# A change to a kernel

A Trainium2 kernel in raw Bass. Each change is traced through the code before it is run; then its result is given, and at the end why.

## The inputs

From the reference program:

~~~python
kernel_name = 'mk_decoder_preln_d4_seqx_r8_21dc7b'
~~~

The reference program's inputs, by name, type and shape:

~~~text
x: float32 [2, 512, 128]
ctx_768: float32 [2, 77, 96]
mask_BxS2_bf1: bool [2, 77]
mask_BxS2_bk0: bool [2, 77]
L0_attn_c_attn_kernel: float32 [384, 128]
L0_attn_c_attn_bias: float32 [384]
L0_attn_c_proj_kernel: float32 [128, 128]
L0_attn_c_proj_bias: float32 [128]
L0_xattn_g_norm: float32 [128]
L0_xattn_null_kv: float32 [2, 64]
L0_xattn_Wq: float32 [128, 1024]
L0_xattn_Wkv: float32 [96, 2048]
L0_xattn_Wout: float32 [1024, 128]
L0_xattn_g_out: float32 [128]
L0_ffn_Wr: float32 [128, 8]
L0_ffn_br: float32 [8]
L0_ffn_W1: float32 [8, 128, 512]
L0_ffn_b1: float32 [8, 512]
L0_ffn_W2: float32 [8, 512, 128]
L0_ffn_b2: float32 [8, 128]
L1_attn_Wq: float32 [128, 16, 64]
L1_attn_Wkv_down: float32 [128, 32]
L1_attn_Wk_up: float32 [32, 16, 64]
L1_attn_Wv_up: float32 [32, 16, 64]
L1_attn_Wout: float32 [16, 64, 128]
L1_xattn_ln_x_g: float32 [96]
L1_xattn_ln_x_b: float32 [96]
L1_xattn_ln_l_g: float32 [128]
L1_xattn_ln_l_b: float32 [128]
L1_xattn_qn_g: float32 [64]
L1_xattn_kn_g: float32 [64]
L1_xattn_Wq: float32 [128, 128]
L1_xattn_Wkv: float32 [256, 96]
L1_xattn_Wlkv: float32 [256, 128]
L1_xattn_Wo: float32 [128, 128]
L1_xattn_bo: float32 [128]
L1_ffn_w_gate: int32 [384, 128]
L1_ffn_w_up: int32 [384, 128]
L1_ffn_w_down: int32 [128, 384]
L2_attn_w_qkv: float32 [384, 128]
L2_attn_w_proj: float32 [128, 128]
L2_attn_b_proj: float32 [128]
L2_xattn_Wq: float32 [128, 128]
L2_xattn_bq: float32 [128]
L2_xattn_Wk: float32 [96, 128]
L2_xattn_bk: float32 [128]
L2_xattn_Wv: float32 [96, 128]
L2_xattn_bv: float32 [128]
L2_xattn_Wo: float32 [128, 128]
L2_xattn_bo: float32 [128]
L2_ffn_norm_weight: float32 [128]
L2_ffn_router_weight: float32 [16, 128]
L2_ffn_router_bias: float32 [16]
L2_ffn_fc1_weight: float32 [16, 512, 128]
L2_ffn_fc1_bias: float32 [16, 512]
L2_ffn_fc2_weight: float32 [16, 128, 512]
L2_ffn_fc2_bias: float32 [16, 128]
L3_attn_conv_w: float32 [128, 4]
L3_attn_Wq: float32 [128, 64]
L3_attn_Wkg: float32 [128, 64]
L3_attn_Wv: float32 [128, 128]
L3_attn_Wg: float32 [128, 128]
L3_attn_bg: float32 [128]
L3_attn_Wout: float32 [128, 128]
L3_attn_aug_balance: float32 [64]
L3_xattn_w_q: float32 [128, 128]
L3_xattn_b_q: float32 [128]
L3_xattn_w_k: float32 [96, 128]
L3_xattn_b_k: float32 [128]
L3_xattn_w_v: float32 [96, 128]
L3_xattn_b_v: float32 [128]
L3_xattn_w_o: float32 [128, 128]
L3_xattn_b_o: float32 [128]
L3_ffn_Wq: float32 [16, 128, 64]
L3_ffn_Wk: float32 [16, 128, 64]
L3_ffn_Wv: float32 [16, 8, 128, 64]
L3_ffn_Wo: float32 [16, 8, 64, 128]
L3_ffn_Wsel_v: float32 [16, 8, 128]
L3_ffn_Wsel_o: float32 [16, 8, 128]
L3_ffn_ln1_g: float32 [128]
L3_ffn_ln1_b: float32 [128]
L3_ffn_ln2_g: float32 [128]
L3_ffn_ln2_b: float32 [128]
L3_ffn_W1: float32 [128, 512]
L3_ffn_b1: float32 [512]
L3_ffn_W2: float32 [512, 128]
L3_ffn_b2: float32 [128]
~~~

## The kernel

This version passes the check below. Parts that the changes do not touch are left out, as marked.

~~~python
from contextlib import ExitStack
import numpy as np
import concourse.bass as bass
import concourse.mybir as mybir
from concourse.alu_op_type import AluOpType as ALU
ACT = mybir.ActivationFunctionType
AX = mybir.AxisListType
F32 = mybir.dt.float32
BF16 = mybir.dt.bfloat16
I32 = mybir.dt.int32
U8 = mybir.dt.uint8
U32 = mybir.dt.uint32
P = 128
B, S = 2, 512
T = B * S
NT = T // P
NQ = S // P
SC, DC = 77, 96
H = 16
BIG = 3.0e38
# ... lines 21 to 36 left out
        self.before_scores, self.after = before_scores or {}, after or {}
# ... lines 38 to 47 left out
        self.eng, self.sem, self.n = eng, sem, 0
    def done(self, instruction):
        instruction.then_inc(self.sem, 1)
        self.n = self.n + 1
        self.eng.wait_ge(self.sem, self.n)
def item(m, name, bank, times=1):
    m.items[name] = (bank, m.used[bank])
    m.used[bank] += times
def fill(m, pe, name, k=0):
    bank, base = m.items[name]
    wait(pe, m.emptied[bank], base + k)
    return m.ps[bank]
def filled(m, name):
    return m.filled[m.items[name][0]]
def read(m, eng, name, k=0):
    bank, base = m.items[name]
    eng.wait_ge(m.filled[bank], base + k + 1)
    return m.ps[bank]
def emptied(m, name):
    return m.emptied[m.items[name][0]]
def copied(m, eng, name, k=0):
    bank, base = m.items[name]
    eng.wait_ge(m.emptied[bank], base + k + 1)
EPS = 1e-5
def half_moments(nc, dve, m, tile, j, twice=False):
    tiles = range(4 * j, 4 * j + 4)
    for t in tiles:
        last = nc.vector.bn_stats(m.stats[:, t, :], tile(t))
    m.dve.done(last)
    for t in tiles:
        last = nc.vector.bn_aggr(m.moments[:, t, :], m.stats[:, t, :])
    m.dve.done(last)
    half = slice(4 * j, 4 * j + 4)
# ... lines 81 to 100 left out
        last = nc.vector.scalar_tensor_tensor(m.xn[:, t, :], tile(t), m.moments[:, t, 0:1], gain, ALU.subtract, ALU.mult)
# ... lines 102 to 105 left out
        last = nc.vector.scalar_tensor_tensor(dst(t), m.xn[:, t, :], m.rstd[:, t:t + 1], added(t), ALU.mult, ALU.add)
# ... lines 107 to 109 left out
        half = slice(4 * j, 4 * j + 4)
# ... lines 111 to 113 left out
IDLE_BANK = 3
def keep_busy(nc, m, n, bank=IDLE_BANK):
    for _ in range(n):
        nc.tensor.matmul(m.ps[bank][:, 0:P], m.ident[:, :], m.ident[:, :], start=True, stop=True, skip_group_check=True)
# ... lines 118 to 127 left out
        bank = fill(m, pe, f"{name}{j}")
# ... lines 129 to 133 left out
        bank = read(m, act, f"{name}{j}")
# ... lines 135 to 142 left out
def attend_tensor(nc, pe, m, a, before=None):
# ... lines 144 to 175 left out
def attend_vector(nc, dve, m, a, before=None):
# ... lines 177 to 193 left out
def attend_scalar(nc, act, m, a, before=None):
# ... lines 195 to 216 left out
GROUP = 4
SETS = B * NQ * GROUP
T_BANKS, O_BANK = (4, 5, 6), 7
class Quad:
    def __init__(self, name, sets0, turns0, group_sets, project_ahead=False):
        self.name, self.sets0, self.group_sets, self.project_ahead = name, sets0, group_sets, project_ahead
        self.turn, self.share, self.ahead = {}, {}, {}
        at = list(turns0)
# ... lines 225 to 237 left out
    def ends_group(self, n):
        return 0 <= n < SETS and (n + 1) % self.group_sets == 0
    def projects(self, i):
        return self.project_ahead and (i + 3) % NQ == 0 and i + 3 < SETS
    def all_taken(self, eng, m, n):
        for bank in range(len(T_BANKS)):
# ... lines 244 to 249 left out
    bank, uses, _ = use
    wait(pe, m.quad_taken[bank], uses)
    return m.ps[T_BANKS[bank]]
def turn_filled(eng, m, use):
    bank, _, count = use
    eng.wait_ge(m.quad_turned, count + 1)
    return m.ps[T_BANKS[bank]]
def quad_scores(nc, pe, m, a, n, heads, q, k, q_ready):
    b, j, qt = quad_set(n)
    q_ready(pe, b, j, qt)
    wait(pe, m.quad_exp, GROUP * (a.sets0 + n) - (GROUP - 1 - heads[1] if n else 0))
# ... lines 261 to 266 left out
def quad_tensor(nc, pe, m, a, q, k, values, q_ready, v_ready, project):
    quad_scores(nc, pe, m, a, 0, (0, 1), q, k, q_ready)
    for i in range(SETS + 2):
# ... lines 270 to 272 left out
        if 0 <= n < SETS:
            for kt in range(n % NQ + 1):
                bank = turn_bank(pe, m, a.turn[n, kt])
                for g in range(GROUP):
                    if kt == 0:
                        pe.wait_ge(m.quad_exp, GROUP * (a.sets0 + n) + g + 1)
# ... lines 279 to 284 left out
        if 0 <= n < SETS:
# ... lines 286 to 297 left out
            if a.ends_group(n):
                nc.tensor.matmul(m.ps[O_BANK][:, 0:P], m.zeros[:, :], m.ident[:, :], start=False, stop=True,
                                 skip_group_check=True).then_inc(filled(m, f"{a.name}o{group}"), 1)
# ... lines 301 to 309 left out
def quad_take(copy, eng, m, a, n, kt):
    wait(eng, m.quad_values, a.sets0 + n - 1)
    bank = turn_filled(eng, m, a.turn[n, kt])
    copy(m.quad_pt[:, n % 2, kt, :], bank).then_inc(m.quad_taken[a.turn[n, kt][0]], 1)
def quad_scalar(nc, act, m, a, sum_column, take_output, take_ahead):
    def copy(out, in_):
        return nc.scalar.activation(out, in_, ACT.Copy)
    for i in range(SETS + 3):
        n = i - 1
        taken = [kt for kt in range(n % NQ + 1) if kt % 2 == 1] if 0 <= n < SETS else []
        if i < SETS:
# ... lines 321 to 324 left out
            for g in range(GROUP):
                act.wait_ge(m.quad_negmax, GROUP * (a.sets0 + i) + g + 1)
                nc.scalar.activation(m.quad_p[:, i % 2, g, 0:keys], m.ps[g][:, 0:keys], ACT.Exp,
                                     bias=m.quad_max[:, i % 2, g:g + 1],
# ... lines 329 to 342 stand in the diff
        one = shares(group)
        pool.wait_ge(m.quad_inverted, first + group + 1)
        heads = one.shape[2]
        nc.gpsimd.tensor_copy(m.quad_wide[:, group % 2, :, :].rearrange("p t (h o) -> p t h o", h=heads),
                              one.rearrange("p t (h o) -> p t h o", o=1).broadcast_to([P, NQ, heads, P // heads])).then_inc(
            m.quad_spread, 1)
        bank, uses, _ = a.share[group]
# ... lines 350 to 353 left out
def quad_vector(nc, dve, m, a, invert, before=None):
    def maxima(n, heads):
        keys = (n % NQ + 1) * P
        for g in heads:
            dve.wait_ge(m.quad_scores, GROUP * (a.sets0 + n) + g + 1)
            nc.vector.tensor_reduce(m.quad_max[:, n % 2, g:g + 1], m.ps[g][:, 0:keys], AX.X, ALU.max,
                                    negate=True).then_inc(m.quad_negmax, 1)
    maxima(0, (0, 1))
    for i in range(SETS + 3):
# ... lines 363 to 378 stand in the diff
        if i + 1 < SETS:
            maxima(i + 1, (0, 1))
def l0_attn_tensor(nc, pe, m):
    w, a = m.w["l0a"], m.quad["l0a"]
# ... lines 383 to 387 left out
    pe.wait_ge(m.consts_cast, 2)
# ... lines 389 to 403 left out
    own = lambda g: slice(32 * g, 32 * g + 32)
# ... lines 405 to 411 left out
def complete(nc, pe, m, name):
    for j in range(2):
        nc.tensor.matmul(m.ps[6 + j][:, 0:P], m.zeros[:, :], m.ident[:, :], start=False, stop=True,
                         skip_group_check=True).then_inc(filled(m, f"{name}{j}"), 1)
def tokens_tensor(nc, pe, m, name, x_t, w):
    for j in range(2):
        bank = fill(m, pe, f"{name}{j}")
# ... lines 419 to 430 left out
        bank = read(m, dve, f"{name}{j}")
        last = nc.vector.tensor_tensor(x[:, 4 * j:4 * j + 4, :], x[:, 4 * j:4 * j + 4, :],
                                       bank[:, :].rearrange("p (t d) -> p t d", d=P), ALU.add)
# ... lines 434 to 437 left out
def l0_attn_scalar(nc, act, m):
# ... lines 439 to 441 left out
    for name, dst, bias in (("l0q", m.q_t, w["bq"]), ("l0k", m.k_t, w["bk"])):
        for j in range(2):
            bank = read(m, act, f"{name}{j}")
            nc.scalar.activation(dst[:, j * S:(j + 1) * S], bank[:, :], ACT.Identity,
                                 bias=bias).then_inc(emptied(m, f"{name}{j}"), 1)
    def take_output(b):
        bank = read(m, act, f"l0ao{b}")
        nc.scalar.activation(m.o_t[:, b * S:(b + 1) * S], bank[:, :], ACT.Copy).then_inc(emptied(m, f"l0ao{b}"), 1)
    quad_scalar(nc, act, m, a, lambda g, b, j, qt: m.quad_sum[:, b, qt, 4 * g + j:4 * g + j + 1], take_output, None)
def l0_attn_vector(nc, dve, m):
# ... lines 452 to 457 left out
    def head_queries(j):
        nc.vector.tensor_scalar(m.head_qs[:, j, :], m.q_t[:, :], m.rows4[:, j:j + 1], None, ALU.mult).then_inc(m.head_q, 1)
    head_queries(0)
    for j in range(2):
        bank = read(m, dve, f"l0v{j}")
# ... lines 463 to 480 left out
XP_BUFFERS = 4
def cross_units():
    return [(b, half, qt) for b in range(B) for half in range(2) for qt in range(NQ)]
def cross_tensor(nc, pe, m, a):
    nk, units = a.nk, cross_units()
    for k in range(XSTEPS + 3 + NQ):
        if k < XSTEPS:
            b, half, qt = units[k]
            wait(pe, m.negmax_ready, a.s0 + k - 1)
            a.scores([m.ps[2 * (k % 2) + e] for e in range(2)], b, half, qt).then_inc(m.scores_ready, 1)
# ... lines 491 to 493 left out
        if 0 <= j < XSTEPS:
            b, half, qt = units[j]
# ... lines 496 to 502 left out
        if j >= 0:
            b, half, i = units[j]
# ... lines 505 to 507 left out
def cross_vector(nc, dve, m, a):
# ... lines 509 to 512 left out
    for k in range(XSTEPS + lag):
        if k < XSTEPS:
# ... lines 515 to 518 left out
            largest = m.xmax[:, k % 2, :].rearrange("p (g h) -> p g h", g=2)
            if a.clip:
                m.dve.done(nc.vector.tensor_scalar(to, scores, a.clip, -a.clip, ALU.min, ALU.max))
                wait(dve, m.negmax_ready, a.s0 + k - 1)
                nc.vector.tensor_reduce(largest, to, AX.X, ALU.max).then_inc(m.xmax_ready, 1)
            else:
                m.dve.done(nc.vector.tensor_reduce(largest, scores, AX.X, ALU.max))
                nc.vector.tensor_tensor(to, scores, spread(m.xmax[:, k % 2, :]), ALU.subtract).then_inc(m.negmax_ready, 1)
# ... lines 527 to 534 left out
def cross_scalar(nc, act, m, a, units=cross_units()):
    nk = a.nk
    for k in range(XSTEPS + 2):
# ... lines 538 to 542 left out
        if j >= 0:
            b, half, qt = units[j]
# ... lines 545 to 552 left out
def cross_gpsimd(nc, pool, m, a):
    nk = a.nk
    heads = lambda k: m.xp[:, k % XP_BUFFERS, 0:8 * nk].rearrange("p (h k) -> p h k", k=nk)
    each = lambda ap: ap.rearrange("p (h o) -> p h o", o=1).broadcast_to([P, 8, nk])
# ... lines 557 to 567 left out
        bank = fill(m, pe, f"{name}{j}")
# ... lines 569 to 575 left out
        bank = fill(m, pe, f"{turn}{j}")
# ... lines 577 to 580 left out
def copy_out_scalar(nc, act, m, name, dst, scale=1.0, bias=0.0):
    for j in range(2):
        bank = read(m, act, f"{name}{j}")
        nc.scalar.activation(dst[:, j * S:(j + 1) * S], bank[:, :], ACT.Identity, scale=scale,
                             bias=bias).then_inc(emptied(m, f"{name}{j}"), 1)
# ... lines 586 to 594 left out
        bank = fill(m, pe, f"l0xk{g}")
# ... lines 596 to 599 left out
        bank = fill(m, pe, f"l0xv{n}")
# ... lines 601 to 607 left out
        bank = fill(m, pe, f"l0xq{n}")
# ... lines 609 to 628 left out
        bank = fill(m, pe, name)
# ... lines 630 to 647 left out
        bank = read(m, act, f"l0xk{g}")
# ... lines 649 to 652 left out
        bank = read(m, act, f"l0xv{n}")
# ... lines 654 to 656 left out
        bank = read(m, act, f"l0xq{2 * g}")
# ... lines 658 to 661 left out
        b, half, i = cross_units()[n]
        bank = read(m, act, f"l0xo{n}")
# ... lines 664 to 685 left out
        bank = read(m, dve, f"l0xq{2 * g + 1}")
# ... lines 687 to 701 left out
def over_tiles(row, tiles=NT):
# ... lines 703 to 742 left out
    bank = fill(m, pe, "l0fr")
    for t in range(NT):
        last = nc.tensor.matmul(bank[:, t * E0:(t + 1) * E0], m.xn_t[:, t * P:(t + 1) * P], w["wr"], start=True, stop=True)
# ... lines 746 to 749 left out
        bank = fill(m, pe, f"l0fg{j}")
# ... lines 751 to 756 left out
        bank = fill(m, pe, f"l0fy{j}")
# ... lines 758 to 789 left out
        bank = read(m, act, f"l0fg{j}")
# ... lines 791 to 809 left out
    bank = read(m, dve, "l0fr")
# ... lines 811 to 856 left out
    bank = fill(m, pe, "l1aa0")
    for h in range(H):
        last = nc.tensor.matmul(bank[:, h * LATENT:(h + 1) * LATENT], w["wq"][0:64, h * P:(h + 1) * P],
                                w["wk_up"][0:64, h * LATENT:(h + 1) * LATENT], start=True, stop=True)
    last.then_inc(filled(m, "l1aa0"), 1)
    bank = fill(m, pe, "l1aw0")
    for h in range(H):
        r, g = divmod(h, GROUP)
        last = nc.tensor.matmul(bank[32 * g:32 * g + 32, r * P:(r + 1) * P], w["wv_up"][0:64, h * LATENT:(h + 1) * LATENT],
                                w["wo"][0:64, h * P:(h + 1) * P], start=True, stop=True, skip_group_check=True)
# ... lines 867 to 871 left out
        bank = fill(m, pe, f"l1al{j}")
        nc.tensor.matmul(bank[:, :], w["down"], m.xn_t[:, j * S:(j + 1) * S], start=True,
                         stop=True).then_inc(filled(m, f"l1al{j}"), 1)
    bank = fill(m, pe, "l1at0")
    for t in range(NT):
        last = nc.tensor.matmul(bank[:, t * LATENT:(t + 1) * LATENT], m.xn_t[:, t * P:(t + 1) * P], w["down"][:, 0:LATENT],
                                start=True, stop=True)
# ... lines 879 to 891 left out
    own = lambda g: slice(32 * g, 32 * g + 32)
# ... lines 893 to 903 left out
    bank = read(m, act, "l1aa0")
    nc.scalar.activation(m.lat_q, bank, ACT.Copy, scale=64 ** -0.5).then_inc(emptied(m, "l1aa0"), 1)
    bank = read(m, act, "l1aw0")
# ... lines 907 to 909 left out
        bank = read(m, act, f"l1al{j}")
        nc.scalar.activation(m.latent_t[:, j * S:(j + 1) * S], bank, ACT.Copy).then_inc(emptied(m, f"l1al{j}"), 1)
    bank = read(m, act, "l1aq0")
# ... lines 913 to 915 left out
        bank = read(m, act, f"l1ao{group}")
        nc.scalar.activation(m.wide[:, r, b * S:(b + 1) * S], bank, ACT.Copy).then_inc(emptied(m, f"l1ao{group}"), 1)
    def take_ahead(group):
        b, r = divmod(group, GROUP)
        bank = turn_filled(act, m, a.ahead[group])
        nc.scalar.activation(m.latent_q[:, r, b * S:(b + 1) * S], bank, ACT.Copy).then_inc(
            m.quad_taken[a.ahead[group][0]], 1)
# ... lines 923 to 927 left out
    bank = read(m, dve, "l1at0")
    nc.vector.tensor_copy(m.v[:, :, 0:LATENT], bank[:, 0:NT * LATENT].rearrange("p (t c) -> p t c", c=LATENT)).then_inc(
        emptied(m, "l1at0"), 1)
    def invert(group):
        b, r = divmod(group, GROUP)
        return nc.vector.reciprocal(m.quad_share[:, b, :, 4 * r:4 * r + 4], m.quad_sum[:, b, :, 4 * r:4 * r + 4])
# ... lines 934 to 959 left out
    bank = fill(m, pe, "l1xc0")
    for b in range(B):
        last = nc.tensor.transpose(bank[0:DC, b * SC:(b + 1) * SC], m.context[:, b, :], m.ident[0:SC, 0:SC])
# ... lines 963 to 965 left out
        bank = fill(m, pe, f"l1xd{b}")
# ... lines 967 to 970 left out
    for name, src in (("l1xqt", m.q_tok), ("l1xkt", m.k_tok)):
# ... lines 972 to 976 left out
    bank = fill(m, pe, "l1xct0")
    for b in range(B):
        last = nc.tensor.transpose(bank[:, b * SC:(b + 1) * SC], m.context_kv[0:SC, b, 0:P], m.ident[0:SC, 0:SC])
# ... lines 980 to 1032 left out
    bank = read(m, act, "l1xc0")
    nc.scalar.activation(m.context_norm_t[0:DC, :], bank[0:DC, 0:B * SC], ACT.Copy).then_inc(emptied(m, "l1xc0"), 1)
    for b in range(B):
        bank = read(m, act, f"l1xd{b}")
# ... lines 1037 to 1040 left out
        bank = read(m, act, f"l1xqt{j}")
# ... lines 1042 to 1044 left out
        bank = read(m, act, f"l1xkt{j}")
# ... lines 1046 to 1050 left out
    bank = read(m, act, "l1xct0")
    for h in range(2):
        own = slice(64 * h, 64 * h + 64)
        last = nc.scalar.activation(m.pair_k[own, 1, h, 0:B * SC], bank[own, 0:B * SC], ACT.Copy, scale=w["kn_g"][own, :])
# ... lines 1055 to 1080 left out
        last = nc.vector.bn_stats(m.stats[0:SC, b, :], m.context[:, b, :])
    d.done(last)
    for b in range(B):
        last = nc.vector.bn_aggr(m.moments[0:SC, b, :], m.stats[0:SC, b, :])
# ... lines 1085 to 1089 left out
        last = nc.vector.tensor_scalar(m.context[:, b, :], m.context[:, b, :], m.moments[0:SC, b, 0:1], m.rstd[0:SC, b:b + 1],
                                       ALU.subtract, ALU.mult)
    d.done(last)
    each = lambda row: row[0:SC, :].rearrange("p (o d) -> p o d", o=1).broadcast_to([SC, B, DC])
# ... lines 1094 to 1096 left out
    heads = lambda ap: ap.rearrange("p t (h d) -> p (t h) d", d=64)
    for name, src, at in (("l1xq", m.q_tok, 0), ("l1xk", m.k_tok, 2 * NT)):
# ... lines 1099 to 1207 left out
        bank = fill(m, pe, f"l2ao{b}") if qt == 0 else m.ps[6 + b]
# ... lines 1209 to 1227 left out
        bank = read(m, act, f"l2av{j}")
# ... lines 1229 to 1251 left out
def narrow_cross(stage, clip=None):
# ... lines 1253 to 1256 left out
    def tensor(nc, pe, m):
# ... lines 1258 to 1278 left out
        own = lambda g: slice(32 * g, 32 * g + 32)
        for k in range(XSTEPS + 5):
            if k < XSTEPS:
                b, half, qt = units[k]
# ... lines 1283 to 1303 left out
            if n >= 0 and n % 2 == 1:
# ... lines 1305 to 1309 left out
                for j in range(GROUP):
                    for g in range(GROUP):
                        last = nc.tensor.matmul(bank[own(g), qt * P:(qt + 1) * P], m.values_own[0:SC, b, g, j, :],
                                                m.xpt[0:SC, g // 2, g % 2 * GROUP + j, qt * P:(qt + 1) * P],
                                                start=qt == 0 and j == 0, stop=qt == NQ - 1 and j == GROUP - 1,
                                                skip_group_check=True)
                last.then_inc(m.pv_done if qt < NQ - 1 else filled(m, f"{stage}o{b}"), 1)
        if clip:
# ... lines 1318 to 1321 left out
            nc.tensor.transpose(bank[0:1, P:2 * P], m.number[:, 0:1], m.ident[:, :]).then_inc(filled(m, f"{stage}g0"), 1)
# ... lines 1323 to 1328 left out
    def scalar(nc, act, m):
# ... lines 1330 to 1332 left out
        nc.scalar.activation(m.context_k[:, :], bank[:, 0:B * SC], ACT.Identity,
                             bias=w["bk"]).then_inc(emptied(m, f"{stage}k0"), 1)
        turn_scalar(nc, act, m, f"{stage}n")
        for j in range(2):
            bank = read(m, act, f"{stage}q{j}")
            nc.scalar.activation(m.q_t[:, j * S:(j + 1) * S], bank, ACT.Identity,
                                 bias=w["bq"]).then_inc(emptied(m, f"{stage}q{j}"), 1)
# ... lines 1340 to 1347 left out
    def vector(nc, dve, m):
# ... lines 1349 to 1365 left out
        if clip:
            d.done(nc.vector.tensor_tensor(m.numbers[:, :], m.xsum[:, :], m.xsum[:, :], ALU.is_equal))
            nc.vector.tensor_reduce(m.number[:, 0:1], m.numbers[:, :], AX.X, ALU.min).then_inc(m.sums_are_numbers, 1)
# ... lines 1369 to 1371 left out
            nc.vector.engine_nop().then_inc(emptied(m, f"{stage}g0"), 1)
            nc.vector.engine_nop().then_inc(m.sums_are_numbers, 1)
            bank = read(m, dve, f"{stage}h0")
            nc.vector.tensor_scalar(m.number[:, 2:3], bank[:, 0:1], 0.5, None, ALU.is_lt).then_inc(emptied(m, f"{stage}h0"), 1)
# ... lines 1376 to 1384 left out
    def gpsimd(nc, pool, m):
# ... lines 1386 to 1388 left out
        for b in range(B):
            for g in range(GROUP):
                mine = m.context_kv[0:SC, b, 32 * g:32 * g + 32].rearrange("p (o d) -> p o d", o=1)
                last = nc.gpsimd.tensor_tensor(m.values_own[0:SC, b, g, :, :], mine.broadcast_to([SC, GROUP, 32]),
                                               m.cols4[0:SC, :, 0:32], ALU.mult)
        last.then_inc(m.narrow_values, 1)
        cross_gpsimd(nc, pool, m, a)
# ... lines 1396 to 1401 stand in the diff
def turned_beside(s):
    return [] if s < E2 - NT else [2 * (s - E2 + NT), 2 * (s - E2 + NT) + 1]
def l2_ffn_sync(nc, sp, m, dram):
    sp.wait_ge(m.ints_cast, 1)
    for n in range(E2):
        if n >= EXPERT_SLOTS:
            sp.wait_ge(m.expert_taken, n - EXPERT_SLOTS + 1)
        sp.dma_start(m.expert_slot[n % EXPERT_SLOTS], dram["s_l2f"][n]).then_inc(m.expert_in[n % EXPERT_SLOTS], 16)
def l2_ffn_tensor(nc, pe, m):
    w = m.w["l2f"]
    pe.wait_ge(m.loaded["l2f"], 16)
# ... lines 1413 to 1433 stand in the diff
        pe.wait_ge(m.chosen_ready, t + 1)
        for j in range(2):
            last = nc.tensor.matmul(m.ps[m.items[f"l2fx{j}"][0]], m.xn[:, t, :], m.wide[:, t, j * S:(j + 1) * S],
                                    start=t == 0, stop=t == NT - 1, skip_group_check=True)
            if t == NT - 1:
                last.then_inc(filled(m, f"l2fx{j}"), 1)
# ... lines 1440 to 1442 left out
    for k in range(E2 + EXPERT_LAG):
# ... lines 1444 to 1451 left out
        if s >= 0:
# ... lines 1453 to 1456 left out
            half = 64 * (s % 2)
# ... lines 1458 to 1461 left out
            for n in turned_beside(s):
# ... lines 1463 to 1468 left out
                last.then_inc(filled(m, f"l2fw{n}"), 1)
    for n in (2 * NT - 2, 2 * NT - 1):
        copied(m, pe, f"l2fw{n}")
    pe.wait_ge(m.expert_taken, E2)
    for j in range(2):
        bank = fill(m, pe, f"l2fy{j}")
        for g in range(E2 // 2):
            last = nc.tensor.matmul(bank, m.v[:, g, :], m.wide[:, g, j * S:(j + 1) * S], start=g == 0,
# ... lines 1477 to 1490 stand in the diff
        bank = read(m, act, f"l2fx{j}")
        nc.scalar.activation(m.chosen_t[:, j * S:(j + 1) * S], bank, ACT.Copy).then_inc(emptied(m, f"l2fx{j}"), 1)
    for k in range(E2 + EXPERT_LAG):
        if k < E2:
# ... lines 1495 to 1500 left out
def take_weighted(copy, eng, m, n):
    t, j = divmod(n, 2)
    bank = read(m, eng, f"l2fw{n}")
    copy(m.wide[:, 4 * j:4 * j + 4, t * P:(t + 1) * P],
         bank.rearrange("p (g q) -> p g q", q=P)).then_inc(emptied(m, f"l2fw{n}"), 1)
def l2_ffn_vector(nc, dve, m):
    w, d = m.w["l2f"], m.dve
    dve.wait_ge(m.loaded["l2f"], 16)
# ... lines 1509 to 1511 left out
    d.done(last)
    for j in range(2):
        root_of_half(dve, m)
        for t in range(4 * j, 4 * j + 4):
# ... lines 1516 to 1554 stand in the diff
                                w["one_to_cap"].rearrange("p (o s) -> p o s", o=1).broadcast_to(shape),
                                m.place[:, t, :].rearrange("p (e o) -> p e o", o=1).broadcast_to(shape),
                                ALU.is_equal).then_inc(m.chosen_ready, 1)
    dve.wait_ge(m.router_exp, 2)
    d.done(nc.vector.tensor_reduce(m.per_token[:, 2, :], probs, AX.X, ALU.add))
    d.done(nc.vector.reciprocal(m.per_token[:, 3, :], m.per_token[:, 2, :]))
    d.done(nc.vector.tensor_tensor(probs, probs, last16(m.per_token[:, 3, :]), ALU.mult))
    d.done(nc.vector.tensor_scalar(m.place[:, :, :], m.place[:, :, :], 0.5, None, ALU.is_gt))
    nc.vector.tensor_tensor(m.place[:, :, :], m.place[:, :, :], probs, ALU.mult).then_inc(m.gates_ready, 1)
# ... lines 1564 to 1568 left out
    for k in range(E2 + EXPERT_LAG):
        if k < E2:
            dve.wait_ge(m.expert_hidden, k + 1)
            bias = m.expert_slot[k % EXPERT_SLOTS][:, 2 * F2:2 * F2 + F2 // P].rearrange("p (c o) -> p c o", o=1)
            nc.vector.tensor_tensor(m.expert_h[:, k % 4, :].rearrange("p (c n) -> p c n", n=CAP),
                                    m.ps[HIDDEN_BANKS[k % 4]][:, 0:F2 // P * CAP].rearrange("p (c n) -> p c n", n=CAP),
                                    bias.broadcast_to([P, F2 // P, CAP]), ALU.add).then_inc(m.expert_biased, 1)
        s = k - EXPERT_LAG
        if s >= 0:
            dve.wait_ge(m.expert_y_ready, s + 1)
            own = slice(64 * (s % 2), 64 * (s % 2) + CAP)
# ... lines 1580 to 1584 left out
    for j in range(2):
        bank = read(m, dve, f"l2fz{j}")
        tiles = slice(4 * j, 4 * j + 4)
        nc.vector.tensor_tensor(m.xn[:, tiles, :], bank.rearrange("p (t d) -> p t d", d=P),
                                m.per_token[:, 1, tiles].rearrange("p (t o) -> p t o", o=1).broadcast_to([P, 4, P]),
                                ALU.mult).then_inc(emptied(m, f"l2fz{j}"), 1)
        copied(m, dve, f"l2fz{j}")
        d.done(nc.vector.tensor_tensor(m.x[:, tiles, :], m.x[:, tiles, :], m.xn[:, tiles, :], ALU.add))
# ... lines 1593 to 1598 stand in the diff
        shape = [P, E2, CAP]
        pool.wait_ge(m.chosen_ready, t + 1)
        split = lambda ap: ap.rearrange("p (e s) -> p e s", s=CAP)
        nc.gpsimd.tensor_tensor(split(m.weighted[:, t, :]), split(m.wide[:, t, :]),
                                m.place[:, t, :].rearrange("p (e o) -> p e o", o=1).broadcast_to(shape),
# ... lines 1604 to 1629 left out
def l3_attn_scalar(nc, act, m):
# ... lines 1631 to 1635 left out
    for t in range(NT):
        bank = read(m, act, f"l3ap{t}")
        nc.scalar.activation(m.wide[:, t, 0:QKVG], bank[:, 0:QKVG], ACT.Copy).then_inc(emptied(m, f"l3ap{t}"), 1)
# ... lines 1639 to 1642 left out
    nc.scalar.activation(decay, decay, ACT.Ln, bias=m.ones_col[:, :]).then_inc(m.gla_exp, 1)
# ... lines 1644 to 1650 left out
    nc.scalar.activation(m.probs16[:, :, :], m.probs16[:, :, :], ACT.Sqrt).then_inc(m.head_rstd_ready, 1)
    turn_scalar(nc, act, m, "l3am")
def l3_attn_vector(nc, dve, m):
# ... lines 1654 to 1660 left out
    ts(y[:, 0:S], m.xn_t[:, 0:S], taps(1), None, ALU.mult).then_inc(m.conv_ready, 1)
    d.done(ts(e[:, 0:S], m.xn_t[:, 0:S], taps(2), None, ALU.mult))
    copied(m, dve, "l3an1")
    stt(y[:, S:T], m.xn_t[:, S:T], taps(1), e[:, 0:S], ALU.mult, ALU.add).then_inc(m.conv_ready, 1)
    q, gate, v, decay, k, qk = g["q"], g["gate"], g["v"], g["decay"], g["k"], g["qk"]
    for j in range(2):
        for t in range(NQ):
            copied(m, dve, f"l3ap{NQ * j + t}")
        half = slice(NQ * j, NQ * j + NQ)
        d.done(ts(k[:, half], gate[:, half], -1.0, None, ALU.mult))
        tt(decay[:, half], gate[:, half], k[:, half], ALU.max).then_inc(m.gate_size_ready, 1)
# ... lines 1672 to 1675 left out
    tt(decay, k, decay, ALU.subtract).then_inc(m.decay_ready, 1)
# ... lines 1677 to 1679 left out
    own, augs = m.place[:, :, :], m.probs16[:, :, :]
# ... lines 1681 to 1701 left out
    for j in range(2):
        half = slice(NQ * j, NQ * j + NQ)
# ... lines 1704 to 1707 left out
def l3_attn_gpsimd(nc, pool, m):
# ... lines 1709 to 1712 left out
    for j in range(2):
# ... lines 1714 to 1716 left out
        tt(part, part, w["bg"].rearrange("p (o n) -> p o n", o=1).broadcast_to([P, NQ, P]), ALU.add).then_inc(m.gla_biased, 1)
# ... lines 1718 to 1746 left out
class Duo:
    def __init__(self):
        self.turn, self.ahead, self.gates = {}, {}, {}
        at = [0] * len(T_BANKS_3)
# ... lines 1751 to 1762 left out
    def ends_group(self, n):
        return 0 <= n < DUOS and (n + 1) % NQ == 0
    def projects(self, i):
        r, w = divmod(i + B * NQ + B * NQ // 2, B * NQ)
        return (r, w // 2, w % 2) if 2 <= r < NPAIR and w < 4 else None
# ... lines 1768 to 1775 left out
def duo_filled(eng, m, use):
    bank, _, count = use
# ... lines 1778 to 1785 left out
def duo_scores(nc, pe, m, n):
# ... lines 1787 to 1790 left out
    for e in range(2):
        own = slice(64 * e, 64 * e + 64)
# ... lines 1793 to 1888 left out
    def maxima(n):
        for e in range(2):
            dve.wait_ge(m.duo_scores, 2 * n + e + 1)
            nc.vector.tensor_reduce(m.duo_max[:, n % 2, e:e + 1], m.ps[2 * (n % 2) + e], AX.X, ALU.max,
                                    negate=True).then_inc(m.duo_negmax, 1)
# ... lines 1894 to 1968 left out
SECOND_PAIR = 64
# ... lines 1970 to 2107 left out
def l3_ffn_scalar(nc, act, m):
# ... lines 2109 to 2123 left out
    for n in range(3, MIXES * NPAIR, 4):
# ... lines 2125 to 2127 left out
        for e in range(E3):
            one = (2 * pair + h) * E3 + e
# ... lines 2130 to 2147 left out
    for k in range(2 * F3 // P):
# ... lines 2149 to 2152 left out
        nc.scalar.activation(m.hidden[:, k % 4, :], m.ps[k % 4], ACT.Relu, bias=w["b1"][:, c:c + 1]).then_inc(
            m.hidden_read, 1)
    copy_out_scalar(nc, act, m, "l3fu", m.y_t)
def l3_ffn_vector(nc, dve, m):
# ... lines 2157 to 2160 left out
    def clamp(n):
# ... lines 2162 to 2164 left out
        nc.vector.engine_nop().then_inc(m.pick_ready, 1)
# ... lines 2166 to 2173 left out
    nc.vector.engine_nop().then_inc(m.value_gates_ready, 1)
# ... lines 2175 to 2181 left out
    for n in range(MIXES * NPAIR):
        if n % 4 != 3:
# ... lines 2184 to 2187 left out
            tt(by_feature(mixed[:, n % 4, :]), by_feature(m.ps[n % MIX_BANKS]),
               gate.rearrange("p (o e) -> p o e", o=1).broadcast_to([P, 64, E3]), ALU.mult).then_inc(m.mixed_by_dve, 1)
# ... lines 2190 to 2195 left out
    for k in range(NPAIR * SPREADS):
        u, b = divmod(k, 2)
        double, at = u // 2, u % 2 * T + b * S
# ... lines 2199 to 2252 left out
def plan(m):
# ... lines 2254 to 2296 left out
    for name, times in (("l1xn", 2), ("l1xq", 2), ("l1xk", 2), ("l1xv", 2), ("l1xc", 1), ("l1xd", 2), ("l1xqt", 2),
                        ("l1xkt", 2), ("l1xct", 1), ("l1xo", 2), ("l1xy", 2)):
        run(name, times)
    run("l1fn", 2)
    run("l1fy", 2)
    run("l1fz", 2)
# ... lines 2303 to 2309 stand in the diff
    run("l3ap", NT)
    run("l3am", 2)
    run("l3ay", 2)
    narrow("l3x", 2)
# ... lines 2314 to 2324 left out
    at = E0 // 2
# ... lines 2326 to 2330 left out
    own = cross = 0
# ... lines 2332 to 2338 left out
def build(nc, shapes, dram, out):
    m = Core()
    with ExitStack() as ctx:
        def sb(name, shape, dt=F32):
            return ctx.enter_context(nc.sbuf_tensor(name, shape, dt))
        def sem(name):
            return ctx.enter_context(nc.semaphore(name))
# ... lines 2346 to 2355 left out
        heads = sb("heads", [P, 4, T])
# ... lines 2357 to 2399 left out
        m.context_k = m.context_norm_t
        m.values_own = heads[:, 0:B, 0:4 * P].rearrange("p b (g j d) -> p b g j d", g=GROUP, d=32)
        m.numbers = sb("numbers", [P, 8 * XSTEPS])
        m.number = sb("number", [P, 3])
# ... lines 2404 to 2415 stand in the diff
        m.expert_h = sb("expert_h", [P, 4, F2 // P * CAP])
        m.rms = sb("rms", [P, 4 * NT + 2 * B])
        m.low_row = sb("low_row", [1, B * SC], BF16)
        m.hidden = m.p
# ... lines 2420 to 2522 left out
        m.consts_cast = sem("consts_cast")
# ... lines 2524 to 2536 left out
        m.quad_exp = sem("quad_exp")
# ... lines 2538 to 2540 left out
        m.quad_inverted = sem("quad_inverted")
        m.quad_spread = sem("quad_spread")
        m.head_q = sem("head_q")
        m.head_v = sem("head_v")
        m.cross_taken = sem("cross_taken")
        m.keys_zero = sem("keys_zero")
        m.cross_ready = sem("cross_ready")
# ... lines 2548 to 2554 stand in the diff
        m.expert_biased = sem("expert_biased")
        m.expert_gelu = sem("expert_gelu")
        m.expert_y_ready = sem("expert_y_ready")
        m.expert_taken = sem("expert_taken")
# ... lines 2559 to 2576 left out
        m.router_less_max = sem("router_less_max")
# ... lines 2578 to 2619 left out
        def _(act):
            act.wait_ge(m.consts_in, 16 * m.n_consts)
            nc.scalar.activation(m.ident_bf[:, :], m.ident[:, :], ACT.Copy).then_inc(m.consts_cast, 1)
            nc.scalar.activation(m.future_bf[:, :], m.wide[:, 2, 0:P], ACT.Copy).then_inc(m.consts_cast, 1)
# ... lines 2624 to 2654 left out
def column(a):
    return a.reshape(-1, 1)
def every(a):
    return np.tile(a.reshape(1, -1), (P, 1))
def layout(v):
    w = v["L0_attn_c_attn_kernel"]
    bias = v["L0_attn_c_attn_bias"]
    packs = {
# ... lines 2663 to 2677 left out
    packs["l1x"] = [
# ... lines 2679 to 2682 left out
        ("kn_g", column(np.tile(v["L1_xattn_kn_g"], 2))), ("bo", every(v["L1_xattn_bo"]))]
    w = v["L2_attn_w_qkv"]
    packs["l1f"] = [("none", np.zeros((P, 1), np.float32))]
    packs["l2a"] = [("wq", w[0:P].T), ("wk", w[P:2 * P].T), ("wv", w[2 * P:].T), ("wo", v["L2_attn_w_proj"].T),
                    ("bo", every(v["L2_attn_b_proj"]))]
# ... lines 2688 to 2694 stand in the diff
    packs["l3a"] = [("wqkvg", split([v["L3_attn_Wq"], v["L3_attn_Wkg"], v["L3_attn_Wv"], v["L3_attn_Wg"]])),
                    ("wo", v["L3_attn_Wout"]), ("bg", every(v["L3_attn_bg"])),
                    ("aug_balance", every(v["L3_attn_aug_balance"])), ("conv", v["L3_attn_conv_w"])]
    packs["l3x"] = [("wq", v["L3_xattn_w_q"]), ("wk", v["L3_xattn_w_k"]), ("wv", v["L3_xattn_w_v"]),
                    ("wo", v["L3_xattn_w_o"]), ("bq", column(v["L3_xattn_b_q"])), ("bk", column(v["L3_xattn_b_k"])),
# ... lines 2700 to 2729 left out
def constants():
    head = np.arange(P) // (P // H)
    own = (head[:, None] == np.arange(H + 1)[None, :]).astype(np.float32)
# ... lines 2733 to 2744 left out
def kernel(**inputs):
# ... lines 2746 to 2748 left out
    packs = layout(v)
# ... lines 2750 to 2762 left out
    dram = {name: nc.dram_tensor(f"in_{name}", a.shape, mybir.dt.from_np(a.dtype), kind="ExternalInput").ap()
            for name, a in arrays.items()}
    dram["scratch_out_gates"] = nc.dram_tensor("scratch_out_gates", (NPAIR, 2, E3, T), F32, kind="Internal").ap()
    dram["scratch_gates"] = nc.dram_tensor("scratch_gates", (E0, T), F32, kind="Internal").ap()
# ... lines 2767 to 2770 left out
~~~

## The check

Each version is built for the chip and then run in the instruction-level simulator with its race detector on. The run must end, and the outputs must be finite and agree with the reference within bounds. A version can fail by a data race, a semaphore race, a deadlock, NaN or inf, wrong values, a read of memory that it has not written, or a refusal by the build. The simulator fills memory that was never written with NaN and refuses most reads of bytes that still belong to an earlier tile.

## Change 1, to the kernel above

~~~diff
--- before.py
+++ after.py
@@ -329,14 +329,14 @@
                                      accum_out=sum_column(g, b, j, qt)).then_inc(m.quad_exp, 1)
                 if g == 1 and a.ends_group(i - 3):
                     take_output((i - 3) // a.group_sets)
-                if g == 1 and a.projects(i - 1):
-                    take_ahead((i + 2) // NQ)
                 if g >= 2 and taken:
                     quad_take(copy, act, m, a, n, taken.pop(0))
         elif a.ends_group(i - 3):
             take_output((i - 3) // a.group_sets)
         for kt in taken:
             quad_take(copy, act, m, a, n, kt)
+        if a.projects(i - 1):
+            take_ahead((i + 2) // NQ)
 def quad_gpsimd(nc, pool, m, a, groups, shares, output):
     first = m.inverted0[a.name]
     for group in range(groups):
@@ -363,16 +363,16 @@
         n = i - 1
         if before and i in before:
             before[i](dve)
+        if i < SETS:
+            maxima(i, (2, 3))
+        if a.ends_group(n):
+            dve.wait_ge(m.quad_exp, GROUP * (a.sets0 + n) + GROUP)
+            invert(n // a.group_sets).then_inc(m.quad_inverted, 1)
         if a.ends_group(i - 3):
             group = (i - 3) // a.group_sets
             wait(dve, m.quad_scaled, m.inverted0[a.name] + group - 1)
             bank = turn_filled(dve, m, a.share[group])
             nc.vector.tensor_copy(m.quad_times[:, group % 2, :], bank).then_inc(m.quad_taken[a.share[group][0]], 1)
-        if i < SETS:
-            maxima(i, (2, 3))
-        if a.ends_group(n):
-            dve.wait_ge(m.quad_exp, GROUP * (a.sets0 + n) + GROUP)
-            invert(n // a.group_sets).then_inc(m.quad_inverted, 1)
         if 0 <= n < SETS:
             for kt in range(0, n % NQ + 1, 2):
                 quad_take(nc.vector.tensor_copy, dve, m, a, n, kt)
@@ -1396,6 +1396,7 @@
     return stage, tensor, scalar, vector, gpsimd, None
 E2, F2 = 16, 512
 CAP = T // E2
+QUARTER = T // 4
 EXPERT_LAG, EXPERT_SLOTS = 3, 8
 HIDDEN_BANKS = (0, 1, 4, 5)
 SLOT_W = 2 * F2 + F2 // P + P
@@ -1413,21 +1414,35 @@
     busy_through_norm(nc, pe, m, 11, 12, 8, 10)
     turn_tensor(nc, pe, m, "l2fn")
     turned(nc, m, pe, "l2fn")
-    for j in range(2):
-        bank = fill(m, pe, f"l2fr{j}")
-        nc.tensor.matmul(bank[0:E2, :], w["router"], m.xn_t[:, j * S:(j + 1) * S], start=True,
-                         stop=True).then_inc(filled(m, f"l2fr{j}"), 1)
-    for name, src in (("l2fl0", m.logits), ("l2fp0", m.places)):
-        if name == "l2fl0":
-            for j in range(2):
-                copied(m, pe, f"l2fr{j}")
-        else:
-            keep_busy(nc, m, 115)
-            pe.wait_ge(m.places_ready, 1)
-        bank = fill(m, pe, name)
-        for t in range(NT):
-            last = nc.tensor.transpose(bank[:, t * E2:(t + 1) * E2], src[0:E2, t * P:(t + 1) * P], m.ident[0:E2, 0:E2])
-        last.then_inc(filled(m, name), 1)
+    bank = fill(m, pe, "l2fr0")
+    for c in range(4):
+        last = nc.tensor.matmul(bank[32 * c:32 * c + 32, 0:QUARTER], w["router"], m.xn_t[:, c * QUARTER:(c + 1) * QUARTER],
+                                start=True, stop=True)
+    last.then_inc(filled(m, "l2fr0"), 1)
+    copied(m, pe, "l2fr0")
+    bank = fill(m, pe, "l2fl0")
+    for t in range(NT):
+        own, at = slice(t // 2 * 32, t // 2 * 32 + E2), t % 2 * P
+        last = nc.tensor.transpose(bank[:, t * E2:(t + 1) * E2], m.logits[own, at:at + P], m.ident[own, own])
+    last.then_inc(filled(m, "l2fl0"), 1)
+    keep_busy(nc, m, 64)
+    pe.wait_ge(m.router_limit, 1)
+    bank = fill(m, pe, "l2fp0")
+    nc.tensor.transpose(bank[:, 0:E2], m.limit_wide[0:E2, :], m.ident[0:E2, 0:E2]).then_inc(filled(m, "l2fp0"), 1)
+    keep_busy(nc, m, 5)
+    pe.wait_ge(m.masks_ready, 1)
+    pe.wait_ge(m.up_to_done, 3)
+    bank = fill(m, pe, "l2fc0")
+    count_to(nc, m, bank, m.level_bf)
+    for t in range(NT):
+        last = nc.tensor.matmul(bank[:, P:P + E2], m.ones_sq[:, :], m.above_bf[:, t, :], start=False, stop=t == NT - 1,
+                                skip_group_check=True)
+    last.then_inc(filled(m, "l2fc0"), 1)
+    keep_busy(nc, m, 8)
+    pe.wait_ge(m.masks_ready, 2)
+    bank = fill(m, pe, "l2fd0")
+    count_to(nc, m, bank, m.above_bf).then_inc(filled(m, "l2fd0"), 1)
+    keep_busy(nc, m, 8)
     for j in range(2):
         fill(m, pe, f"l2fx{j}")
     for t in range(NT):
@@ -1477,14 +1492,25 @@
                                     stop=g == E2 // 2 - 1)
         last.then_inc(filled(m, f"l2fy{j}"), 1)
     turn_back_tensor(nc, pe, m, "l2fy", "l2fz")
+def count_to(nc, m, bank, mask):
+    last = nc.tensor.matmul(bank[:, 0:P], m.up_to[:, :], mask[:, :, :].rearrange("p t e -> p (t e)"), start=True, stop=False,
+                            skip_group_check=True)
+    for t in range(NT - 1):
+        rest = NT - 1 - t
+        last = nc.tensor.matmul(bank[:, (t + 1) * E2:P].rearrange("p (n e) -> p n e", e=E2), m.ones_sq[:, :],
+                                mask[:, t:t + 1, :].broadcast_to([P, rest, E2]), start=False, stop=t == NT - 2,
+                                skip_group_check=True)
+    return last
 def l2_ffn_scalar(nc, act, m):
     w = m.w["l2f"]
     act.wait_ge(m.loaded["l2f"], 16)
     turn_scalar(nc, act, m, "l2fn")
-    for j in range(2):
-        bank = read(m, act, f"l2fr{j}")
-        nc.scalar.activation(m.logits[0:E2, j * S:(j + 1) * S], bank[0:E2, :], ACT.Identity,
-                             bias=w["router_b"][0:E2, :]).then_inc(emptied(m, f"l2fr{j}"), 1)
+    bank = read(m, act, "l2fr0")
+    nc.scalar.activation(m.logits[:, 0:QUARTER], bank[:, 0:QUARTER], ACT.Identity,
+                         bias=w["router_b"]).then_inc(emptied(m, "l2fr0"), 1)
+    bank = read(m, act, "l2fl0")
+    nc.scalar.activation(m.token_logits[:, :, :], bank[:, 0:P].rearrange("p (t e) -> p t e", e=E2),
+                         ACT.Copy).then_inc(emptied(m, "l2fl0"), 1)
     act.wait_ge(m.router_less_max, 2)
     nc.scalar.activation(m.probs16[:, :, :], m.probs16[:, :, :], ACT.Exp).then_inc(m.router_exp, 1)
     for j in range(2):
@@ -1516,39 +1542,45 @@
             last = nc.vector.tensor_scalar(m.xn[:, t, :], m.xn[:, t, :], m.rstd[:, t:t + 1], None, ALU.mult)
         last.then_inc(m.xn_ready, 1)
     m.turns_dve += 2
-    for j in range(2):
-        copied(m, dve, f"l2fr{j}")
-    src = m.logits[0:E2, :]
-    for r in range(CAP // 8):
-        d.done(nc.vector.max(m.top8[0:E2, r % 2, :], src))
-        if r < CAP // 8 - 1:
-            d.done(nc.vector.match_replace(m.left[0:E2, :], m.top8[0:E2, r % 2, :], src, -BIG))
-            src = m.left[0:E2, :]
-    limit = m.top8[0:E2, (CAP // 8 - 1) % 2, 7:8]
-    above, level, count = m.left[0:E2, :], m.places[0:E2, :], m.running[0:E2, :]
-    one = m.ones_col[0:E2, 0:1].broadcast_to([E2, T])
-    d.done(nc.vector.tensor_scalar(above, m.logits[0:E2, :], limit, None, ALU.is_gt))
-    d.done(nc.vector.tensor_reduce(m.needed[0:E2, 0:1], above, AX.X, ALU.add))
-    d.done(nc.vector.tensor_scalar(m.needed[0:E2, 1:2], m.needed[0:E2, 0:1], -1.0, float(CAP), ALU.mult, ALU.add))
-    d.done(nc.vector.tensor_scalar(level, m.logits[0:E2, :], limit, None, ALU.is_equal))
-    d.done(nc.vector.tensor_tensor_scan(count, one, level, 0.0, ALU.mult, ALU.add))
-    d.done(nc.vector.tensor_scalar(count, count, m.needed[0:E2, 1:2], None, ALU.is_le))
-    d.done(nc.vector.tensor_tensor(level, level, count, ALU.mult))
-    d.done(nc.vector.tensor_tensor(above, above, level, ALU.add))
-    d.done(nc.vector.tensor_tensor_scan(count, one, above, 0.0, ALU.mult, ALU.add))
-    nc.vector.tensor_tensor(level, count, above, ALU.mult).then_inc(m.places_ready, 1)
-    probs = m.probs16[:, :, :]
+    def largest(src, left, lists):
+        for r in range(CAP // 8):
+            top = lists[:, 8 * r:8 * r + 8]
+            d.done(nc.vector.max(top, src))
+            if r < CAP // 8 - 1:
+                d.done(nc.vector.match_replace(left, top, src, -BIG))
+                src = left
+    copied(m, dve, "l2fr0")
+    largest(m.logits[:, 0:QUARTER], m.left[:, 0:QUARTER], m.lists[:, 0, :])
+    for c in range(4):
+        last = nc.vector.tensor_copy(m.places[0:E2, c * CAP:(c + 1) * CAP], m.lists[32 * c:32 * c + E2, 0, :])
+    d.done(last)
+    largest(m.places[0:E2, 0:QUARTER], m.left[0:E2, 0:QUARTER], m.lists[0:E2, 1, :])
+    nc.vector.tensor_copy(m.limit_wide[0:E2, :], m.lists[0:E2, 1, CAP - 1:CAP].broadcast_to([E2, P])).then_inc(m.router_limit, 1)
+    probs, logits = m.probs16[:, :, :], m.token_logits[:, :, :]
     last16 = lambda ap: ap.rearrange("p (t o) -> p t o", o=1).broadcast_to([P, NT, E2])
-    bank = read(m, dve, "l2fl0")
-    logits = bank[:, 0:NT * E2].rearrange("p (t e) -> p t e", e=E2)
+    each = lambda ap: ap.rearrange("p (o e) -> p o e", o=1).broadcast_to([P, NT, E2])
+    by_tile = lambda ap: ap.rearrange("p (t e) -> p t e", e=E2)
+    copied(m, dve, "l2fl0")
+    bank = read(m, dve, "l2fp0")
+    nc.vector.tensor_tensor(m.level_bf[:, :, :], logits, each(bank[:, 0:E2]), ALU.is_equal)
+    d.done(nc.vector.tensor_tensor(m.above_bf[:, :, :], logits, each(bank[:, 0:E2]), ALU.is_gt))
+    nc.vector.engine_nop().then_inc(emptied(m, "l2fp0"), 1)
+    nc.vector.engine_nop().then_inc(m.masks_ready, 1)
     d.done(nc.vector.tensor_reduce(m.per_token[:, 1, :], logits, AX.X, ALU.max))
-    nc.vector.tensor_tensor(probs, logits, last16(m.per_token[:, 1, :]), ALU.subtract).then_inc(emptied(m, "l2fl0"), 1)
-    copied(m, dve, "l2fl0")
-    nc.vector.engine_nop().then_inc(m.router_less_max, 1)
-    bank = read(m, dve, "l2fp0")
-    nc.vector.tensor_copy(m.place[:, :, :], bank[:, 0:NT * E2].rearrange("p (t e) -> p t e", e=E2)).then_inc(
-        emptied(m, "l2fp0"), 1)
-    copied(m, dve, "l2fp0")
+    d.done(nc.vector.tensor_tensor(probs, logits, last16(m.per_token[:, 1, :]), ALU.subtract))
+    nc.vector.engine_nop().then_inc(m.router_less_max, 2)
+    bank = read(m, dve, "l2fc0")
+    d.done(nc.vector.tensor_scalar(m.needed[:, :], bank[:, P:P + E2], -1.0, float(CAP), ALU.mult, ALU.add))
+    nc.vector.tensor_tensor(m.place[:, :, :], by_tile(bank[:, 0:P]), each(m.needed[:, :]), ALU.is_le).then_inc(
+        emptied(m, "l2fc0"), 1)
+    copied(m, dve, "l2fc0")
+    d.done(nc.vector.tensor_tensor(m.level_bf[:, :, :], m.level_bf[:, :, :], m.place[:, :, :], ALU.mult))
+    nc.vector.tensor_tensor(m.above_bf[:, :, :], m.above_bf[:, :, :], m.level_bf[:, :, :], ALU.add).then_inc(m.masks_ready, 1)
+    bank = read(m, dve, "l2fd0")
+    dve.wait_ge(m.masks_ready, 2)
+    nc.vector.tensor_tensor(m.place[:, :, :], by_tile(bank[:, 0:P]), m.above_bf[:, :, :], ALU.mult).then_inc(
+        emptied(m, "l2fd0"), 1)
+    copied(m, dve, "l2fd0")
     for t in range(NT):
         shape = [P, E2, CAP]
         nc.vector.tensor_tensor(m.wide[:, t, :].rearrange("p (e s) -> p e s", s=CAP),
@@ -1593,6 +1625,11 @@
         if j == 0:
             half_moments(nc, dve, m, lambda t: m.x[:, t, :], 0)
 def l2_ffn_gpsimd(nc, pool, m):
+    pool.wait_ge(m.consts_cast, 2)
+    nc.gpsimd.memset(m.ones_sq[:, :], 1.0).then_inc(m.up_to_done, 1)
+    nc.gpsimd.tensor_scalar(m.up_to[:, :], m.future_bf[:, :], -1.0, None, ALU.is_lt).then_inc(m.up_to_done, 1)
+    pool.wait_ge(m.up_to_done, 2)
+    nc.gpsimd.tensor_tensor(m.up_to[:, :], m.up_to[:, :], m.ident_bf[:, :], ALU.add).then_inc(m.up_to_done, 1)
     norm_gpsimd(nc, pool, m)
     pool.wait_ge(m.gates_ready, 2)
     for t in range(NT):
@@ -2303,7 +2340,7 @@
     for name in ("n", "q", "k", "v", "o", "y"):
         run(f"l2a{name}", 2)
     narrow("l2x", 0)
-    for name, times in (("l2fn", 2), ("l2fr", 2), ("l2fl", 1), ("l2fp", 1), ("l2fx", 2), ("l2fw", 2 * NT), ("l2fy", 2),
+    for name, times in (("l2fn", 2), ("l2fr", 1), ("l2fl", 1), ("l2fp", 1), ("l2fc", 1), ("l2fd", 1), ("l2fx", 2), ("l2fw", 2 * NT), ("l2fy", 2),
                         ("l2fz", 2)):
         run(name, times)
     run("l3an", 2)
@@ -2404,12 +2441,18 @@
         m.average = sb("average", [P, B])
         m.share = sb("share", [P, 1])
         m.ones_row = sb("ones_row", [1, P])
-        m.logits, m.left, m.places, m.running = m.q_t, m.k_t, m.o_t, heads[:, 0, :]
+        m.logits, m.left, m.places = m.q_t, m.k_t, m.o_t
         m.probs16 = sb("probs16", [P, NT, E2])
         m.place = sb("place", [P, NT, E2])
         m.gla_past = sb("gla_past", [P, NQ, H])
-        m.top8 = sb("top8", [P, 2, 8])
-        m.needed = sb("needed", [P, 2])
+        m.lists = sb("lists", [P, 2, CAP])
+        m.limit_wide = sb("limit_wide", [E2, P])
+        m.token_logits = sb("token_logits", [P, NT, E2])
+        m.above_bf = sb("above_bf", [P, NT, E2], BF16)
+        m.level_bf = sb("level_bf", [P, NT, E2], BF16)
+        m.up_to = sb("up_to", [P, P], BF16)
+        m.ones_sq = sb("ones_sq", [P, P], BF16)
+        m.needed = sb("needed", [P, E2])
         m.ones_col = sb("ones_col", [P, 1])
         m.chosen_t = m.xn_t
         m.weighted = m.pt[:, :, :, :].rearrange("p n (a b) s -> p (n a) (b s)", b=2)
@@ -2548,7 +2591,9 @@
         m.context_in = sem("context_in")
         m.stage_done = sem("stage_done")
         m.gates_out = sem("gates_out")
-        m.places_ready = sem("places_ready")
+        m.router_limit = sem("router_limit")
+        m.masks_ready = sem("masks_ready")
+        m.up_to_done = sem("up_to_done")
         m.chosen_ready = sem("chosen_ready")
         m.weighted_ready = sem("weighted_ready")
         m.expert_hidden = sem("expert_hidden")
@@ -2688,7 +2733,8 @@
     packs["l2x"] = [("wq", v["L2_xattn_Wq"]), ("wk", v["L2_xattn_Wk"]), ("wv", v["L2_xattn_Wv"]), ("wo", v["L2_xattn_Wo"]),
                     ("bq", column(v["L2_xattn_bq"])), ("bk", column(v["L2_xattn_bk"])), ("bv", every(v["L2_xattn_bv"])),
                     ("bo", every(v["L2_xattn_bo"]))]
-    packs["l2f"] = [("router", v["L2_ffn_router_weight"].T), ("router_b", column(v["L2_ffn_router_bias"])),
+    packs["l2f"] = [("router", np.pad(v["L2_ffn_router_weight"].T, ((0, 0), (0, 32 - E2)))),
+                    ("router_b", column(np.tile(np.pad(v["L2_ffn_router_bias"], (0, 32 - E2)), 4))),
                     ("norm_w", every(v["L2_ffn_norm_weight"])),
                     ("one_to_cap", every(np.arange(1, CAP + 1, dtype=np.float32)))]
     split = lambda g: np.concatenate(g, axis=1)
~~~

### Trace

1. The diff, in order:
 - `quad_scalar`: `take_ahead` moves from g == 1 to after the `taken` copies (`quad_taken`, `quad_turned`).
 - `quad_vector`: `maxima(i, (2, 3))` and `invert` move ahead of the `share` copy into `quad_times`.
 - `QUARTER` = 256.
 - `l2_ffn_tensor`: four-quadrant router matmul, per-tile transposes, limit transpose, two `count_to` counts; `keep_busy` changes.
 - `count_to` is new.
 - `l2_ffn_scalar`: one logits copy and a new `token_logits` copy.
 - `l2_ffn_vector`: two-level top-64, masks, counts; semaphores `router_limit`, `masks_ready`, `router_less_max`.
 - `l2_ffn_gpsimd`: builds `ones_sq` and `up_to`, counted by `up_to_done`.
 - `plan`: `l2fr` 2 to 1, plus `l2fc` and `l2fd`.
 - `build`: buffers and semaphores.
 - `layout`: router and bias padded to 32 and 4 x 32 rows.

2. Scalar move. `a.projects(i - 1)` needs (i + 2) % 4 == 0: i = 2, 6, 10. At i = 2, n = 1 and `taken` = [1]; `quad_take` of kt 1 now precedes `take_ahead(1)`. Could PE need the ahead bank back before kt 1 is turned? n = 1 has two turns, and T_BANKS has three banks. The bank order in the constructor and the PE lines are left out. Each fill waits `quad_taken[bank]` for its own use count, so no overwrite can follow. No cycle shows in the printed lines.

3. Vector move. Could `invert` before the share copy close a cycle? It waits `quad_exp` for set n = i - 1, which ScalarE issues in its own trip i - 1, before its trip i. `maxima(i, (2, 3))` waits scores of set i. A cycle would need PE to wait for the share's bank before those scores; the PE lines that would say so are left out. `maxima` and `invert` write `quad_max` and `quad_share`, not the `quad_times` the copy writes. Nothing printed fails.

4. Router matmul. `w["router"]` is now [128, 32], so c = 0..3 writes partitions 0-31, 32-63, 64-95 and 96-127, columns 0:256, 1 KiB of a 2 KiB bank. Each `start=True` clears its own quadrant only, as the Trainium skill's PSUM page has the zero region. ScalarE reads all 128 partitions; padded rows are written as zeros, bias included, so no NaN enters `logits[:, 0:256]`.

5. Transposes to `l2fl0`. t = 0, 1 read partitions 0-15; t = 2, 3 read 32-47; t = 6, 7 read 96-111, with `at` 0 or 128. Token t * 128 lies in quarter t // 2, so the addresses are right, and `ident[own, own]` is a 16 x 16 identity on the same partitions. Do different row tiles write one bank? Yes: t = 1 then t = 2 change from row tile 0 to 32 with no wait between, both into the same bank and all four quadrants. The skill's PSUM page says that different row tiles must not access one bank at the same time and that software must order them. This is a real hazard on the chip; the tensor engine page says matmuls start and complete in program order, but different row groups overlap. The two write disjoint columns from one queue, so an access-pair detector that takes queue order would see no unordered pair. This stays open as a possible B.

6. Top 64. CAP = 64, so r runs 0..7, `lists[:, 8r:8r+8]` ends at 64, and seven `match_replace` passes follow. Each step ends in `d.done`. The four copies move partitions 32c to 32c + 15 into `places[0:16, 64c:64c+64]`, filling 256 columns, then the second `largest` reads them after `d.done(last)`. The global 64 largest lie in the union of each quarter's 64 largest, ties included in value. `lists[0:16, 1, 63]` is the limit, broadcast into `limit_wide` [16, 128]; its increment gates PE's transpose. `bank[:, 0:16]` then holds each expert's limit in every partition.

7. Masks. Two `tensor_tensor` instructions have SBUF logits and one PSUM operand, which is legal. Only the second is waited for; is `level_bf` complete? The skill calls VectorE strict FIFO, and the nop's `masks_ready` increment follows the later write's completion. PE waits 1 and then `up_to_done` 3.

8. Pool. `memset` gives 1, `tensor_scalar` 2, wait 2, then the add gives 3. `consts_cast` 2 covers both `ident_bf` and `future_bf`. All operands are SBUF. If `future_bf` is large and negative above the diagonal, `up_to[p, f]` is 1 for p <= f, the lhsT that an inclusive count needs; the constant is left out.

9. `count_to`. The first matmul starts columns 0:128. t = 0 adds tile 0's totals to columns 16:128 (7 copies), t = 3 to 64:128 (4), t = 6 to 112:128 (1). In `l2fc0` columns 128:144 have clear bits after the `start`, so the first `ones_sq` matmul overwrites and the other seven add: total above per expert. `needed` = 64 minus that. Rank among equals is compared with `needed`, the same selection as the removed scan.

10. Reuse of masks. `level_bf` and `above_bf` are rewritten after `read(... "l2fc0")`, which follows PE's last matmul reading them. `masks_ready` becomes 2 on the add; PE then counts `above_bf` into `l2fd0`; `place` = count x mask, and `copied` closes before the loop on `place`.

11. Bank bookkeeping. PE fills in the order fr, fl, fp, fc, fd, the order of the plan list. Each name has one `filled` and one `emptied` increment. `emptied` of `l2fl0` comes from ScalarE, of `l2fp0` from the nop after `d.done`. Does the number of items shift banks for later names? `complete` uses `m.ps[6 + j]` for `{name}{j}`, which suggests the bank follows the index and not a running total; `run` itself is left out.

12. `router_less_max`. The old code added 1 and ScalarE waited 2, so an earlier stage supplied 1. The nop now adds 2, giving 3; the wait for 2 still cannot pass at 1. A later waiter is not visible. Is an increment of 2 on a compute instruction allowed? The skill's overview gives compute semaphores steps of 1, but no printed line shows a refusal.

13. Space. New SBUF is 512 + 512 + 512 + 256 + 256 + 256 + 256 + 64 = 2624 bytes per partition, less 72 removed; the total cannot be formed. `m.running` and `top8` are dropped with every printed use.

14. Weighing. No printed line yields a certain fault. The riskiest new access is the row-tile change within the `l2fl0` bank, possible as B; what speaks for it is the single in-order PE queue with disjoint columns, and the one `filled` increment on the last transpose before ScalarE reads. The increment of 2 and the unseen quad order are smaller risks. The forecast is a pass, with a bank conflict as the leading alternative.

Verdict before the run: it passes the check (chance of passing: 66 in 100).

### Result

The version failed with a data race.

~~~text
PsumBankConflict: PSUM bank conflict (core 0): PE WRITE(psum) and the earlier PE WRITE(psum) both use PSUM bank 6, partitions 0-31, and nothing orders them: the earlier instruction is PE instruction #3546 and engine PE is only synchronized with PE instructions through #3544. PSUM collision: two Tensor Engine matmuls from different row tiles (stationary operands at SBUF partitions 0 and 32, tiling mode 32x128) write the same PSUM bank quadrant (partitions 0-127 and 0-127) without ordering. The PE array runs different row tiles of one tiling mode concurrently; on trn2 this is NRT error 1004 (PSUM_COLLISION) at 4 or more fp32 columns per matmul and silently wrong sums at 1-2 columns.
Prior Instruction I-12787 :  PE Matmult out=[dt.float32@psum_set+3088:[[4096, 128], [1, 16]]] in=[dt.float32@ident_set:[[128, 16], [1, 16]], dt.float32@q_t_set+128:[[1024, 16], [1, 128]]] start_tensor_calc=True stop_tensor_calc=True is_transpose=True tile_size=(32, 128) tile_position=(0, 0) 
Current Instruction I-12788 :  PE Matmult out=[dt.float32@psum_set+3104:[[4096, 128], [1, 16]]] in=[dt.float32@ident_set+4128:[[128, 16], [1, 16]], dt.float32@q_t_set+32768:[[1024, 16], [1, 128]]] start_tensor_calc=True stop_tensor_calc=True is_transpose=True tile_size=(32, 128) tile_position=(32, 0) 
~~~

## Trying a fix

Step 5 found it: instruction #3546 is the t = 1 transpose from partitions 0-15 and the current one t = 2 from 32-47, row tiles 0 and 32 in bank 6. Queue order is not enough. Full 128-row transposes leave no row tiles to order; t = 3 to 4 and 5 to 6 slip alike.

~~~diff
--- before.py
+++ after.py
@@ -1422,7 +1422,6 @@
     copied(m, pe, "l2fr0")
     bank = fill(m, pe, "l2fl0")
-    for t in range(NT):
-        own, at = slice(t // 2 * 32, t // 2 * 32 + E2), t % 2 * P
-        last = nc.tensor.transpose(bank[:, t * E2:(t + 1) * E2], m.logits[own, at:at + P], m.ident[own, own])
+    for h in range(2):
+        last = nc.tensor.transpose(bank[:, h * P:(h + 1) * P], m.logits[:, h * P:(h + 1) * P], m.ident[:, :])
     last.then_inc(filled(m, "l2fl0"), 1)
     keep_busy(nc, m, 64)
@@ -1510,6 +1509,8 @@
                          bias=w["router_b"]).then_inc(emptied(m, "l2fr0"), 1)
     bank = read(m, act, "l2fl0")
-    nc.scalar.activation(m.token_logits[:, :, :], bank[:, 0:P].rearrange("p (t e) -> p t e", e=E2),
-                         ACT.Copy).then_inc(emptied(m, "l2fl0"), 1)
+    for h in range(2):
+        last = nc.scalar.activation(m.token_logits[:, :, :].rearrange("p (c h) e -> p c h e", h=2)[:, :, h, :],
+                                    bank[:, h * P:(h + 1) * P].rearrange("p (c e) -> p c e", e=32)[:, :, 0:E2], ACT.Copy)
+    last.then_inc(emptied(m, "l2fl0"), 1)
     act.wait_ge(m.router_less_max, 2)
     nc.scalar.activation(m.probs16[:, :, :], m.probs16[:, :, :], ACT.Exp).then_inc(m.router_exp, 1)
~~~

Both transposes use all 128 rows, so no row tile changes inside the bank. Column 128h + 32c + e holds expert e of tile 2c + h, which the two ScalarE copies put in `token_logits`; 256 columns fit the 512 of a bank. Padded rows are written zeros. The risks are the new strided views and a second fault behind this one, such as the unseen quad order or the increment of 2. A pass is likelier. Chance of passing: 82 in 100.

The patched version passed the check.

The run confirms that the row-tile change was the fault: the patched version passes (not run on a chip), and the increment of 2 on `router_less_max` does not fail there. The patch cures it, since each transpose now takes all 128 partitions of `m.logits`, and adds no wait. It gives up only the single `token_logits` copy, now two; the four-quadrant router matmul stays. The run tests both hunks together.

## Why change 1 failed

By the Trainium skill's PSUM page, software must order TensorE writes from different row tiles of one tiling mode into one bank and quadrant. Before the change every transpose read `src[0:E2, ...]`, one row tile, so queue order was enough.

A chip would be harmed: that page gives error 1004 at four or more fp32 columns per matmul, and these write 16. No chip run of this kernel is shown (not run).

The trace in hindsight. Step 5 found the pair and cited the rule, then weakened it: "an access-pair detector that takes queue order would see no unordered pair". That was assumed without checking. Queue order does not cover different row tiles of one tiling mode, and disjoint columns do not help either: the collision goes by bank and quadrant.

The printed code had it all: `own` at 0 then 32, `bank[:, ...]` spanning all partitions, and only the last transpose carrying an increment. Step 14 then ranked a certain violation below a pass, so its "No printed line yields a certain fault" is false.

Step 12's smaller doubt, the increment of 2 on `router_less_max`, stays in the patched version and did not fail there. The counts in steps 9 and 13 recount correctly. Step 2 stops its list of trips early: with `SETS` at 32, `a.projects(i - 1)` holds at i = 2, 6, 10, 14, 18, 22 and 26, which does not bear on the fault.

To carry over. When a loop of matmuls or transposes into one PSUM bank starts its operands at different 32-partition bases, list each one's row tile, tiling mode and output quadrants; two row tiles of one tiling mode in one bank and quadrant need a wait or an explicit drain, whatever the queue order or the columns.
